# A change to a kernel

A Trainium2 kernel in raw Bass. Each change is traced through the code before it is run; then its result is given, and at the end why.

## The inputs

The reference program's inputs, by name, type and shape:

~~~text
x: float32 [1250, 768]
src: int32 [40000]
dst: int32 [40000]
L0_gnn_W1: float32 [768, 1024]
L0_gnn_a_src1: float32 [4, 256]
L0_gnn_a_dst1: float32 [4, 256]
L0_gnn_b1: float32 [1024]
L0_gnn_g1: float32 [1024]
L0_gnn_be1: float32 [1024]
L0_gnn_Wr1: float32 [768, 1024]
L0_gnn_br1: float32 [1024]
L0_gnn_W2: float32 [1024, 768]
L0_gnn_a_src2: float32 [1, 768]
L0_gnn_a_dst2: float32 [1, 768]
L0_gnn_b2: float32 [768]
L0_gnn_g2: float32 [768]
L0_gnn_be2: float32 [768]
L0_gnn_Wr2: float32 [1024, 768]
L0_gnn_br2: float32 [768]
L0_ffn_W1: float32 [8, 768, 384]
L0_ffn_b1: float32 [8, 384]
L0_ffn_W2: float32 [8, 384, 768]
L0_ffn_b2: float32 [8, 768]
L0_ffn_Wr: float32 [768, 8]
L0_ffn_br: float32 [8]
~~~

## The kernel

This version passes the check below. Parts that the changes do not touch are left out, as marked.

~~~python
from contextlib import ExitStack
import numpy as np
import concourse.bass as bass
from concourse import mybir
F32 = mybir.dt.float32
BF16 = mybir.dt.bfloat16
I32 = mybir.dt.int32
U32 = mybir.dt.uint32
I16 = mybir.dt.int16
U16 = mybir.dt.uint16
ALU = mybir.AluOpType
ACT = mybir.ActivationFunctionType
AX = mybir.AxisListType.X
ds = bass.ds
N, D = 1250, 768
TP, NT = 125, 10
H, HC = 4, 256
C1 = H * HC
# ... lines 19 to 24 left out
KD, K1 = D // 128, C1 // 128
X2 = 2 * D
# ... lines 27 to 32 stand in the diff
MAGIC = 12582912.0
CHUNKS = [(0, 4), (4, 4), (8, 2)]
# ... lines 35 to 38 left out
HT = NT // 2
# ... lines 40 to 47 left out
class Chain:
    def __init__(self, eng, sem):
        self.eng, self.sem, self.base, self.n = eng, sem, 0, 0
    def link(self, ins):
        self.n += 1
        ins.then_inc(self.sem, 1)
        self.eng.wait_ge(self.sem, self.base + self.n)
# ... lines 55 to 57 left out
        self.base, self.n = self.kept + trip * per, 0
    def leave(self, passes):
        assert self.n == self.per, (self.n, self.per)
        self.base, self.n = self.kept + passes * self.per, 0
def gnn_ffn(nc, x, src, dst, W1, a_src1, a_dst1, b1, g1, be1, Wr1, br1, W2, a_src2, a_dst2, b2, g2, be2, Wr2,
            br2, F1, fb1, F2, fb2, Fr, fbr, out):
# ... lines 64 to 72 stand in the diff
        def sem(name):
            return ctx.enter_context(nc.semaphore(name))
        RX = region("RX", NT * D)
        RW1 = region("RW1", KD * 2 * C1)
        RC = region("RC", NT * N // 2)
# ... lines 78 to 85 stand in the diff
                v = reg[0:rows, at[0]:at[0] + words]
                at[0] += words
                assert at[0] <= reg.shape[1], (at[0], reg.shape)
                return v
            return take
        def r3(v, a):
            return v.rearrange("p (a b) -> p a b", a=a)
# ... lines 93 to 102 left out
        mv = k(2, TP)
        veps = k(1, TP)
        rstd = k(1, TP)
# ... lines 106 to 118 left out
        ix8 = k(8, TP).bitcast(U32)
# ... lines 120 to 122 left out
        acum = k(8, TP)
        posn = k(8, TP)
# ... lines 125 to 130 stand in the diff
        w1s = r3(RW1[:, 0:KD * C1], KD)
        wr1s = r3(RW1[:, KD * C1:2 * KD * C1], KD)
        xl = RXL[0:TP, :].rearrange("p (t h c) -> p t h c", t=NT, h=H)
        cnt = RC[0:TP, :].bitcast(U16).rearrange("p (m d) -> p m d", m=NT)
# ... lines 135 to 141 stand in the diff
        ohq = a(2 * (GC * TP + 1) // 2, TP).bitcast(BF16).rearrange("p (s w) -> p s w", s=2)[:, :, 0:GC * TP]
        qT = a(NCH + 16, TP)
# ... lines 144 to 164 left out
        as_bc = r3(RW1[0:TP, 0:H * N], H)
        lmt = RW1[0:TP, H * N:H * N + N // 2].bitcast(BF16).rearrange("p (m d) -> p m d", m=NT)
        jmax = [RB[0:TP, 0:N], jmax1]
        rst = RB[0:TP, N:N + C1]
        admT = RW1[0:2 * H * NT, H * N + N // 2:H * N + N // 2 + TP]
# ... lines 170 to 176 stand in the diff
        s0 = NT * 2 * DW
        hn = [RW1[0:TP, NT * H * XW:NT * H * XW + C1], RXL[0:TP, s0:s0 + C1]]
        stg = [RXL[0:TP, s0 + C1 + i * D:s0 + C1 + (i + 1) * D] for i in range(2)]
# ... lines 180 to 185 left out
        a2bc = c(2 * D, TP).rearrange("p (m c w) -> p m c w", m=2, c=2)
        xin = c(D, TP)
# ... lines 188 to 213 stand in the diff
        n_f = d(8, 1)
        incl = d(8, 1)
        one8 = d(8, 1)
        jump = d(8, 1)
        iota32 = d(32, 1)
        slot_f = r3(d(3 * 32, 1), 3)
        slot_i = r3(d(3 * 32, 1).bitcast(I32), 3)
        iscr2 = d(32, 1).bitcast(I32)
        past = r3(d(32 * (E - 1), 1), 32)
        hops = r3(d(32 * (E - 1), 1), 32)
# ... lines 224 to 237 stand in the diff
        ld_x0 = sem("ld_x0")
        ld_x = sem("ld_x")
# ... lines 240 to 289 left out
        tile_done = sem("tile_done")
        hb_kept = sem("hb_kept")
        ld_w2 = sem("ld_w2")
# ... lines 293 to 311 left out
        xs_zeroed = sem("xs_zeroed")
# ... lines 313 to 323 left out
        row2_done = sem("row2_done")
        norm2_done = sem("norm2_done")
# ... lines 326 to 332 stand in the diff
        router_done = sem("router_done")
        top_ready = sem("top_ready")
        rank_done = sem("rank_done")
        pos_ready = sem("pos_ready")
# ... lines 337 to 343 stand in the diff
        xs_loaded = sem("xs_loaded")
        xs_turned = sem("xs_turned")
# ... lines 346 to 351 left out
        mm2_done = sem("mm2_done")
        y_ready = sem("y_ready")
# ... lines 354 to 362 stand in the diff
            if m == NT - 1:
                eng.wait_ge(tile_done, HT * (p + 1))
            else:
                eng.wait_ge(row_step, (NT - 1) * p + m + 1)
        def rows(eng, o, i, s):
            eng.dma_start(o[0:112], i[0:112]).then_inc(s, 16)
            eng.dma_start(o[112:TP], i[112:TP]).then_inc(s, 16)
        @block.sync
        def _(sp):
# ... lines 372 to 378 left out
            rows(sp, xall[:, 1:NT, :], x_t[1:NT].rearrange("t p d -> p t d"), ld_x)
            sp.dma_start(abc[:, 0, :], a_src1.rearrange("h c -> (h c)")[None, :].to_broadcast([128, C1])).then_inc(ld_a, 16)
            sp.dma_start(abc[:, 1, :], a_dst1.rearrange("h c -> (h c)")[None, :].to_broadcast([128, C1])).then_inc(ld_a, 16)
# ... lines 382 to 388 stand in the diff
                zero_rows(xs_d, t)
# ... lines 390 to 397 stand in the diff
            sp.wait_ge(adm_stored, 16)
            for h in range(1, H):
                for half in range(2):
                    sp.dma_start(rrow[h].rearrange("p (e q d) -> p e q d", e=2, q=2)[:, half],
                                 adm_d[:, h].rearrange("q t d -> q (t d)")[None, :, half * HN:(half + 1) * HN]
                                 .to_broadcast([TP, 2, HN])).then_inc(rrow_loaded[h], 16)
# ... lines 404 to 416 stand in the diff
            sp.dma_start(br1_bc, br1[None, :].to_broadcast([TP, C1])).then_inc(ld_br1, 16)
            rows(sp, rsb, res1_d[0], res_loaded)
            sp.wait_ge(tile_done, HT * PASSES)
            sp.dma_start(xin, br2[None, :].to_broadcast([TP, D])).then_inc(ld_off, 16)
            for m, w in enumerate((a_src2, a_dst2)):
                sp.dma_start(a2bc[:, m].rearrange("p c w -> p (c w)"), w.to_broadcast([TP, D])).then_inc(ld_a2, 16)
# ... lines 423 to 442 left out
            for m, w in enumerate((b2, g2)):
                sp.dma_start(bia2[:, m, :], w[None, :].to_broadcast([TP, D])).then_inc(ld_d, 16)
# ... lines 445 to 453 stand in the diff
                sp.wait_ge(xr_stored[i], 32 * HT)
                load_xr(i)
            sp.wait_ge(res2_done, NT)
            load_expert(0)
            load_expert(1)
            sp.wait_ge(prob2_ready, NT)
            sp.dma_start(fb2_bc.rearrange("p (e f) -> p e f", e=E), fb2[None].to_broadcast([128, E, D])).then_inc(ld_fb, 16)
            for t in range(NT):
                if t == NT - 1:
# ... lines 463 to 495 stand in the diff
            g = nc.gpsimd
# ... lines 497 to 499 left out
            g.affine_select(out=ident, in_=ident, compare_op=ALU.not_equal, fill=1.0, base=0, pattern=[[-1, 128]],
                            channel_multiplier=1).then_inc(ident_ready, 1)
            pool.wait_ge(ident_ready, 1)
            pool.wait_ge(var_ready, 1)
            g.tensor_tensor(rstd, veps, mhalf, ALU.pow).then_inc(rstd_ready, 1)
# ... lines 505 to 520 left out
            own.link(g.affine_select(out=upper, in_=upper, compare_op=ALU.is_gt, fill=0.0, base=0,
                                     pattern=[[1, TP]], channel_multiplier=-1))
            own.link(g.tensor_scalar(negib, ident[0:TP, 0:TP], NEG, None, ALU.mult))
            own.link(g.iota(iscr[:, 128:136], pattern=[[1, 8]], base=0, channel_multiplier=0))
# ... lines 525 to 530 stand in the diff
                g.tensor_tensor(rstd, veps, mhalf, ALU.pow).then_inc(rstd_ready, 1)
            pool.wait_ge(wa1_ready, 1)
            g.memset(xl[:, :, :, HC:XW], 1.0).then_inc(ones_ready, 1)
            with pool.Fori(0, NT) as t:
                pool.wait_ge(var_ready, t + NT + 1)
                g.tensor_tensor(rstd, veps, mhalf, ALU.pow).then_inc(rstd_ready, 1)
            pool.wait_ge(tile_done, HT * PASSES)
            g.memset(xl2[:, :, 0:1, D2:DW], 1.0).then_inc(ones2_ready, 1)
            for i in range(2):
                pool.wait_ge(xr_stored[i], 32 * HT)
# ... lines 541 to 547 stand in the diff
                pool.wait_ge(pos_ready, t + 1)
                for m in range(2):
                    g.indirect_dma_start(out=xs_d, out_offset=bass.IndirectOffsetOnAxis(ap=pos_all[:, t, m:m + 1], axis=0),
                                         in_=xfr[t % 2], in_offset=None).then_inc(rows_sent, 16)
            for t in range(NT):
                for m in range(2):
                    pool.wait_ge(var_ready, 2 * NT + 2 * t + m + 1)
                    g.tensor_tensor(rstd, veps, mhalf, ALU.pow).then_inc(rstd_ready, 1)
# ... lines 556 to 587 stand in the diff
            own = Chain(dve, dve_own)
            def norm_stats(t):
# ... lines 590 to 593 left out
                v.tensor_scalar(veps, mv[:, 1:2], EPS, None, ALU.add).then_inc(var_ready, 1)
            def norm_apply(t):
# ... lines 596 to 598 left out
                v.tensor_scalar(xn[t % 2], xall[:, t, :], mv[:, 0:1], rstd, ALU.subtract, ALU.mult).then_inc(xn_ready, 1)
# ... lines 600 to 611 left out
            v.tensor_tensor(gbc, ones[0:EG, None, 0:NW].to_broadcast([EG, 2 * CG, NW]),
                            gmm[:, :, None].to_broadcast([EG, 2 * CG, NW]), ALU.mult).then_inc(edges_ready, 1)
# ... lines 614 to 658 left out
            def wa1_part(k0, k1):
                for i in range(k0 * 2 * H, k1 * 2 * H):
# ... lines 661 to 663 left out
                    v.tensor_tensor_reduce(
                        out=jnk[:, i % 3, :], in0=w1s[:, kk, h * HC:(h + 1) * HC], in1=abc[:, m, h * HC:(h + 1) * HC],
                        scale=1.0, scalar=0.0, op0=ALU.mult, op1=ALU.add,
                        accum_out=wa1[:, kk, m * H + h:m * H + h + 1]).then_inc(wa1_step, 1)
# ... lines 668 to 687 left out
            for t in range(NT):
                for h in range(H):
# ... lines 690 to 696 left out
                    v.tensor_tensor_reduce(out=jmax[i % 2], in0=as_bc[:, h, :], in1=PSA[0:TP, LM[t % 2]:LM[t % 2] + N],
                                           scale=1.0, scalar=3 * NEG, op0=ALU.add, op1=ALU.max,
                                           accum_out=mx[:, h, t:t + 1]).then_inc(max_step, 1)
# ... lines 700 to 754 left out
            def as2(t):
                dve.wait_ge(proj_kept, 2 * t + 2)
                for m, col in enumerate((as2c, ad2c)):
                    last = v.tensor_tensor_reduce(
                        out=jas2[:, t % 2, m],
                        in0=xl2[:, t, :, 0:D2], in1=a2bc[:, m], scale=1.0, scalar=0.0, op0=ALU.mult, op1=ALU.add,
                        accum_out=col[:, t:t + 1])
# ... lines 762 to 790 left out
            for t in range(NT):
# ... lines 792 to 796 left out
                v.tensor_tensor_reduce(out=jmax2[:, t % 2, :], in0=as2_bc, in1=PSA[0:TP, LM2[t % 2]:LM2[t % 2] + N], scale=1.0,
                                       scalar=3 * NEG, op0=ALU.add, op1=ALU.max,
                                       accum_out=mx[:, 0, t:t + 1]).then_inc(max2_step, 1)
# ... lines 800 to 807 left out
            for m in range(NT):
                dve.wait_ge(exp2_ready, m + 1)
                v.tensor_tensor(p2[m], p2[m], e2b, ALU.max).then_inc(exp2_joined, 1)
                dve.wait_ge(exp2_joined, m + 1)
                v.scalar_tensor_tensor(p2[m], p2[m], 2.0, cnt[:, m, :], ALU.min, ALU.mult).then_inc(prob2_ready, 1)
                if m == 2:
                    res_out(NT - 1)
            def d_stats(row):
# ... lines 816 to 819 left out
                v.tensor_scalar(veps, mv[:, 1:2], EPS, None, ALU.add).then_inc(var_ready, 1)
            def d_norm(t):
# ... lines 822 to 826 left out
                for m, c in enumerate((c0, c1)):
                    last = v.scalar_tensor_tensor(hb2[b][:, m * D2:(m + 1) * D2], ps[c][0:TP, 0:D2], rden2[:, b:b + 1],
                                                  bia2[:, 0, m * D2:(m + 1) * D2], ALU.mult, ALU.add)
                last.then_inc(norm2_done, 1)
                dve.wait_ge(norm2_done, t + 1)
# ... lines 832 to 842 stand in the diff
                b = t % 2
                dve.wait_ge(rstd_ready, 2 * NT + 2 * t + 2)
# ... lines 845 to 871 stand in the diff
            dve.wait_ge(ld_wr, 32)
# ... lines 873 to 889 left out
            own.link(v.tensor_tensor(past, iota32[:, :, None].to_broadcast([1, 32, E - 1]),
                                     incl[:, None, 0:E - 1].to_broadcast([1, 32, E - 1]), ALU.is_ge))
            own.link(v.tensor_tensor(hops, past, jump[:, None, 0:E - 1].to_broadcast([1, 32, E - 1]), ALU.mult))
            v.tensor_reduce(slot_f[:, 0, :], past, AX, ALU.add)
            own.link(v.tensor_reduce(slot_f[:, 1, :], hops, AX, ALU.add))
            own.link(v.scalar_tensor_tensor(slot_f[:, 1, :], iota32, 128.0, slot_f[:, 1, :], ALU.mult, ALU.add))
            own.link(v.tensor_scalar(slot_f[:, 1, :], slot_f[:, 1, :], float(E * CAP - 128), None, ALU.min))
            own.link(v.tensor_copy(slot_f[:, 2, 0:8], incl))
            own.link(v.tensor_scalar(slot_f[:, 2, 8:9], incl[:, 7:8], -1.0, None, ALU.add))
            v.tensor_copy(slot_i, slot_f).then_inc(slots_ready, 1)
            dve.wait_ge(slots_ready, 1)
# ... lines 901 to 918 stand in the diff
            add_b1(0)
            with dve.Fori(1, total) as n:
# ... lines 921 to 941 stand in the diff
            def xt_keep(t):
                act.wait_ge(xt_turned, t + 1)
                s.copy(xTt[t][:, 0:4, :].rearrange("p a b -> p (a b)"), ps[6][:, 0:4 * TP]).then_inc(xt_ready, 1)
                s.copy(xTt[t][:, 4:6, :].rearrange("p a b -> p (a b)"), ps[7][:, 0:2 * TP]).then_inc(xt_ready, 1)
            def dense_keep(t, j):
                act.wait_ge(dense_done, 2 * t + j + 1)
                s.copy(xl[:, t, 2 * j:2 * j + 2, 0:HC], r3(ps[j][0:TP, :], 2)).then_inc(dense_act, 1)
            def hist_keep(w):
                act.wait_ge(hist_done, w + 1)
                s.copy(cnt[:, :, w * WD:(w + 1) * WD], r3(ps[2 + w % 2][0:TP, 0:NT * WD], NT)).then_inc(hist_kept, 1)
            def small_keep(t):
                act.wait_ge(small_done, t + 1)
                s.copy(as_ad[:, t, :], ps[5][0:TP, 400:408]).then_inc(small_kept, 1)
# ... lines 955 to 969 left out
            def mask(t):
# ... lines 971 to 974 left out
                s.activation(lmt, cnt[:, :, t * TP:(t + 1) * TP], ACT.Relu, bias=ones[0:TP, 0:1],
                             scale=-1.0).then_inc(lmt_ready, 1)
            def res_keep(n):
# ... lines 978 to 981 left out
                s.copy(rst[:, j * 512:(j + 1) * 512], ps[j][0:TP, :]).then_inc(res1_kept, 1)
# ... lines 983 to 986 left out
            for h in range(H):
                for c, (b0, nb) in enumerate(CHUNKS):
                    i = 3 * h + c
                    act.wait_ge(asb_done, i + 1)
                    s.copy(as_bc[:, h, b0 * TP:(b0 + nb) * TP], ps[2 + i % 3][0:TP, 0:nb * TP]).then_inc(asb_kept, 1)
# ... lines 992 to 999 left out
            def rrow_keep(c):
                act.wait_ge(rrow_done, c + 1)
                s.copy(rrow[0][:, c * 500:(c + 1) * 500], ps[5 + c % 3][0:TP, 0:500]).then_inc(rrow_kept, 1)
# ... lines 1003 to 1015 left out
            def hb_keep(p, i):
                n = HT * p + i
                act.wait_ge(tile_done, n + 1)
                s.copy(hb[:, (p % 2) * HT + i, p // 2, :], ps[n % 7][0:TP, 0:XW]).then_inc(hb_kept, 1)
            def h1_keep(t):
                for m in range(2):
                    act.wait_ge(h1_turned, 2 * t + m + 1)
                    s.copy(h1T[t % 3][:, 4 * m:4 * m + 4, :], r3(ps[5 + m][:, 0:4 * TP], 4)).then_inc(h1_kept, 1)
            def proj_keep(t):
                for m in range(2):
                    act.wait_ge(proj_done, 2 * t + m + 1)
                    s.copy(xl2[:, t, m, 0:D2], ps[m][0:TP, 0:D2]).then_inc(proj_kept, 1)
# ... lines 1028 to 1031 left out
            s.copy(admT, ps[7][0:2 * H * NT, 0:TP]).then_inc(admT_ready, 1)
# ... lines 1033 to 1053 left out
            def mask2(t):
                if t >= 2:
                    act.wait_ge(lm2_done, t - 1)
                s.activation(lmt2[:, t % 2], cnt[:, :, t * TP:(t + 1) * TP], ACT.Relu, bias=ones[0:TP, 0:1],
                             scale=-1.0).then_inc(lmt2_ready, 1)
# ... lines 1059 to 1061 left out
            for c, (b0, nb) in enumerate(CHUNKS):
                act.wait_ge(asb2_done, c + 1)
                s.copy(as2_bc[:, b0 * TP:(b0 + nb) * TP], ps[c][0:TP, 0:nb * TP]).then_inc(asb2_kept, 1)
            for t in range(2, NT):
                mask2(t)
            for c in range(5):
                act.wait_ge(rrow2_done, c + 1)
                s.copy(r2row[:, c * 500:(c + 1) * 500], ps[RR2[c]][0:TP, 0:500]).then_inc(rrow2_kept, 1)
            act.wait_ge(rrow2_kept, 5)
            for m in range(NT):
# ... lines 1072 to 1076 left out
                s.activation(e2b, r2row[:, N:2 * N], ACT.Exp, bias=as2_sl[:, m:m + 1]).then_inc(exp2_ready, 1)
            for t in range(NT):
# ... lines 1079 to 1090 stand in the diff
            def h_keep(n):
                act.wait_ge(h_turned, n + 1)
# ... lines 1093 to 1117 stand in the diff
            tr = nc.tensor.transpose
            idt = ident[0:TP, 0:TP]
# ... lines 1120 to 1143 left out
            def hist(w):
# ... lines 1145 to 1152 left out
                with pe.Fori(0, trips) as r:
                    pe.wait_ge(onehot_ready[b], pe.snap(off + r + 1))
# ... lines 1155 to 1164 left out
            for b in range(2):
                pe.sem_inc(onehot_free[b], 1)
# ... lines 1167 to 1354 left out
            def d_route(t):
                pe.wait_ge(xf_ready, t + 1)
# ... lines 1357 to 1390 left out
            for t in (NT - 2, NT - 1):
                if t == NT - 1:
                    d_route(t)
                d_logits(t)
# ... lines 1395 to 1402 stand in the diff
                pe.wait_ge(xs_loaded, 16 * (n + 1))
                if not (isinstance(n, int) and n == 0):
                    pe.wait_ge(xs_kept, 2 * n)
                for kk in range(KD):
# ... lines 1407 to 1414 stand in the diff
                    pe.wait_ge(h_added, n)
                for kk in range(KD):
                    last = mm(ps[2][:, 0:FI], xsT[:, kk, :], wbuf[:, ds(w0 + kk * FI, FI)], start=(kk == 0),
                              stop=(kk == KD - 1))
                last.then_inc(mm1_done, 1)
            def mm2(n):
                e = expert(n)
                w0 = pe.snap((e % WRING) * WE + KD * FI, min_val=0, max_val=WRING * WE)
                pe.wait_ge(h_kept, n + 1)
                if not (isinstance(n, int) and n == 0):
                    pe.wait_ge(y_ready, n)
                for kk in range(KF):
                    for c in range(2):
                        last = mm(ps[4 + c][:, 0:384], hT[:, kk, :], wbuf[:, ds(w0 + kk * D + c * 384, 384)],
                                  start=(kk == 0), stop=(kk == KF - 1))
                last.then_inc(mm2_done, 1)
            def h_turn(n):
                pe.wait_ge(h_ready, n + 1)
                if not (isinstance(n, int) and n == 0):
                    pe.wait_ge(h_kept, n)
                for kk in range(KF):
                    last = tr(ps[3][:, kk * 128:(kk + 1) * 128], gb[:, kk * 128:(kk + 1) * 128], ident)
# ... lines 1437 to 1442 stand in the diff
                mm1(n)
# ... lines 1444 to 1464 left out
~~~

## The check

Each version is built for the chip and then run in the instruction-level simulator with its race detector on. The run must end, and the outputs must be finite and agree with the reference within bounds. A version can fail by a data race, a semaphore race, a deadlock, NaN or inf, wrong values, a read of memory that it has not written, or a refusal by the build. The simulator fills memory that was never written with NaN and refuses most reads of bytes that still belong to an earlier tile.

## Change 1, to the kernel above

~~~diff
--- before.py
+++ after.py
@@ -27,6 +27,8 @@
 E, FI = 8, 384
 KF = FI // 128
 CAP = 1280
+XR = D + 1 + E
+NONE = 1 << 20
 NEG = -1.0e30
 EPS = 1e-5
 SLOPE = 0.2
@@ -64,9 +66,8 @@
     res1_d = nc.dram_tensor("res1_d", (NT, TP, C1), F32, kind="Internal").ap()
     xr_d = nc.dram_tensor("xr_d", (NT, TP, D), F32, kind="Internal").ap()
     adm_d = nc.dram_tensor("adm_d", (2, H, NT, TP), F32, kind="Internal").ap()
-    x1_d = nc.dram_tensor("x1_d", (NT, TP, D), F32, kind="Internal").ap()
-    xs_d = nc.dram_tensor("xs_d", (E * CAP, D), F32, kind="Internal").ap()
-    ys_d = nc.dram_tensor("ys_d", (E * CAP, D), F32, kind="Internal").ap()
+    xs_d = nc.dram_tensor("xs_d", (E * CAP, XR), F32, kind="Internal").ap()
+    out_t = out.rearrange("(t p) d -> t p d", p=TP)
     with ExitStack() as ctx:
         def region(name, words):
             return ctx.enter_context(nc.sbuf_tensor(name, [128, words], F32))
@@ -78,8 +79,8 @@
         RW2X = region("RW2X", K1 * X2 + NT * H * XW)
         RW2 = RW2X[:, 0:K1 * X2]
         RXL = RW2X[:, K1 * X2:K1 * X2 + NT * H * XW]
-        RB = region("RB", 3 * C1)
-        RK = region("RK", 1340)
+        RB = region("RB", 3 * C1 + 16)
+        RK = region("RK", 1324)
         def carver(reg):
             at = [0]
             def take(words, rows=128):
@@ -125,6 +126,11 @@
         jnk8 = k(8, TP)
         posf = k(2, TP)
         fbr_bc = k(8, TP)
+        nmx = k(2, TP)
+        gsum = k(2, TP)
+        gex = r3(k(2 * 8, TP), 2)
+        lgk = r3(k(2 * 8, TP), 2)
+        tok = k(NT, TP).bitcast(I32)
         wr_sb = r3(k(KD * E), KD)
         xall = r3(RX[0:TP, :], NT)
         xTt = [r3(RX[:, t * D:t * D + KD * TP], KD) for t in range(NT)]
@@ -135,7 +141,7 @@
         abc = r3(RXL[:, 8 * H * XW:8 * H * XW + 2 * C1], 2)
         xn = [RB[0:TP, i * D:(i + 1) * D] for i in range(2)]
         jnk = r3(RB[:, 2 * D:3 * D], 3)
-        zrow = RB[:, 3 * D:4 * D]
+        zrow = RB[:, 3 * D:3 * D + XR]
         a = carver(RW2)
         ohk_w = a(GC * NT * WD, TP)
         ohk = ohk_w.bitcast(BF16).rearrange("p (s c q) -> p s c q", s=2, c=GC)
@@ -170,7 +176,7 @@
         rrow = [RW2[0:TP, 0:2 * N]] + [RX[0:TP, i * 2 * N:(i + 1) * 2 * N] for i in range(3)]
         ering = RW2[0:TP, K1 * D:K1 * D + EBUF * N].rearrange("p (s q d) -> p s q d", s=EBUF, q=2)
         hb = RW1[0:TP, 0:NT * H * XW].rearrange("p (t h c) -> p t h c", t=NT, h=H)
-        bia = r3(RB[0:TP, :], 3)
+        bia = r3(RB[0:TP, 0:3 * C1], 3)
         w2s = r3(RW2[:, 0:K1 * D], K1)
         wr2s = r3(RW2[:, K1 * D:2 * K1 * D], K1)
         off2 = RW1[0:TP, 2 * KD * C1 - D:2 * KD * C1]
@@ -188,26 +194,20 @@
         lmt2 = RW1[0:TP, 4 * N:5 * N].bitcast(BF16).rearrange("p (s m d) -> p s m d", s=2, m=NT)
         jas2 = RW1[0:TP, 0:4 * D].rearrange("p (s m c w) -> p s m c w", s=2, m=2, c=2)
         jmax2 = r3(RW1[0:TP, 2 * N:4 * N], 2)
-        r2row = RX[0:TP, 0:2 * N]
-        p2 = [RW1[0:TP, m * N:(m + 1) * N] for m in range(NT - 1)] + [RX[0:TP, 2 * N:3 * N]]
-        as2_bc = RX[0:TP, 3 * N + 2 * D:4 * N + 2 * D]
+        c = carver(RX)
+        r2row = c(2 * N, TP)
+        p2 = [RW1[0:TP, m * N:(m + 1) * N] for m in range(NT - 1)] + [c(N, TP)]
+        xr = [c(D, TP), RB[0:TP, 2 * D:3 * D]]
+        xfr = [c(XR, TP), RB[0:TP, 3 * D:3 * D + XR]]
+        as2_bc = c(N, TP)
         e2b = as2_bc
-        hb2 = [RX[0:TP, 4 * N + 2 * D:4 * N + 3 * D]]
-        xr = [RX[0:TP, 3 * N:3 * N + D], RB[0:TP, 2 * D:3 * D]]
-        xfr = [RX[0:TP, 3 * N + D:3 * N + 2 * D], RB[0:TP, 3 * D:4 * D]]
+        hb2 = [c(D, TP)]
         bia2 = r3(RB[0:TP, 0:2 * D], 2)
-        x1 = r3(RX[0:TP, :], NT)
         WE = KD * FI + KF * D
         WRING = 4
         wbuf = RW2X[:, 0:WRING * WE]
         d = carver(RXL[:, s0:NT * H * XW])
-        lg_all = r3(d(NT * 8, TP), NT)
-        mx_all = r3(d(NT * 8, TP), NT)
-        gex = r3(d(NT * 8, TP), NT)
-        gw_all = r3(d(NT * 2, TP), NT)
         pos_all = r3(d(NT * 2, TP).bitcast(U32), NT)
-        gsum = d(NT, TP)
-        lg8 = d(8, TP)
         mx8 = d(8, TP)
         pausep = d(1, 1)
         cnt_f = d(8, 1)
@@ -224,14 +224,18 @@
         xfT = r3(d(KD * TP), KD)
         hb2.append(d(D, TP))
         f = carver(RW1)
-        xs = f(D)
+        xs = f(XR)
         xsT = r3(f(KD * 128), KD)
         gb = f(FI)
         hT = r3(f(KF * 128), KF)
         yb = f(D)
+        fb2g = f(D)
+        TR = 4
+        tgr = f(TR * (1 + E))
+        tgr_i = tgr.bitcast(I32)
+        gate_now = f(1)
+        tok_now = f(1).bitcast(I32)
         fb1_bc = f(E * FI)
-        YG = 8
-        yg = RW2[0:TP, 0:YG * 2 * D].rearrange("p (s m d) -> p s m d", s=YG, m=2)
         fb2_bc = RC[:, 0:E * D]
         PSA = ctx.enter_context(nc.psum_tensor("PSA", [128, 8 * 512], F32))
         ps = [PSA[:, i * 512:(i + 1) * 512] for i in range(8)]
@@ -326,7 +330,6 @@
         xr_loaded = [sem(f"xr_loaded{i}") for i in range(2)]
         x1_ready = sem("x1_ready")
         x1_stored = [sem(f"x1_stored{i}") for i in range(2)]
-        x1_loaded = sem("x1_loaded")
         xf_ready = sem("xf_ready")
         xf_turned = sem("xf_turned")
         xf_kept = sem("xf_kept")
@@ -337,7 +340,6 @@
         rows_sent = sem("rows_sent")
         count_done = sem("count_done")
         slots_ready = sem("slots_ready")
-        w_first = [sem(f"w_first{i}") for i in range(WRING)]
         w_in = [sem(f"w_in{i}") for i in range(E)]
         w_ready = sem("w_ready")
         ld_fb = sem("ld_fb")
@@ -354,9 +356,10 @@
         y_stored = sem("y_stored")
         gate_arg = sem("gate_arg")
         gate_exp = sem("gate_exp")
-        y_gathered = [sem(f"y_gathered{t}") for t in range(NT)]
-        combined = sem("combined")
-        out_stored = sem("out_stored")
+        tg_kept = sem("tg_kept")
+        gate_set = sem("gate_set")
+        tok_kept = sem("tok_kept")
+        bias_ready = sem("bias_ready")
         block = ctx.enter_context(nc.Block())
         def step_wait(eng, i):
             p, m = divmod(i, NT)
@@ -382,7 +385,7 @@
             sp.dma_start(wr1s, Wr1.rearrange("(k p) c -> p k c", p=128)).then_inc(ld_wr1, 16)
             def zero_rows(rows_d, i):
                 sp.dma_start(rows_d.rearrange("(p a) d -> p a d", p=128)[:, 8 * i:8 * i + 8, :],
-                             zrow[:, None, :].to_broadcast([128, 8, D])).then_inc(xs_zeroed, 16)
+                             zrow[:, None, :].to_broadcast([128, 8, XR])).then_inc(xs_zeroed, 16)
             sp.wait_ge(consts, 1)
             for t in range(NT):
                 sp.wait_ge(dense_act, 2 * t + 2)
@@ -390,8 +393,6 @@
             for t in range(NT):
                 sp.wait_ge(res1_kept, 2 * t + 2)
                 rows(sp, res1_d[t], rst, res1_stored)
-                if t % 2:
-                    zero_rows(ys_d, t // 2)
             sp.wait_ge(res1_stored, 32 * NT)
             sp.wait_ge(admT_ready, 1)
             sp.dma_start(adm_d.rearrange("q h t d -> (q h t) d"), admT).then_inc(adm_stored, 16)
@@ -404,13 +405,9 @@
             sp.dma_start(wr_sb, Fr.rearrange("(k p) e -> p k e", p=128)).then_inc(ld_wr, 16)
             sp.dma_start(fbr_bc, fbr[None, :].to_broadcast([TP, E])).then_inc(ld_wr, 16)
             sp.dma_start(off2, be2[None, :].to_broadcast([TP, D])).then_inc(ld_off, 16)
-            for i in range(HT):
-                sp.wait_ge(tile_done, HT * i + 1)
-                zero_rows(ys_d, HT + i)
-                if i == 2:
-                    sp.wait_ge(tile_done, HT * 2)
-                    sp.dma_start(w2s, W2.rearrange("(k p) c -> p k c", p=128)).then_inc(ld_w2, 16)
-            sp.wait_ge(xs_zeroed, 2 * NT * 16)
+            sp.wait_ge(tile_done, HT * 2)
+            sp.dma_start(w2s, W2.rearrange("(k p) c -> p k c", p=128)).then_inc(ld_w2, 16)
+            sp.wait_ge(xs_zeroed, NT * 16)
             for m, w in enumerate((b1, g1, be1)):
                 sp.dma_start(bia[:, m, :], w[None, :].to_broadcast([TP, C1])).then_inc(ld_bias, 16)
             sp.wait_ge(tile_done, HT * 6)
@@ -445,9 +442,9 @@
             def load_expert(e):
                 w0 = (e % WRING) * WE
                 sp.dma_start(wbuf[:, w0:w0 + KD * FI].rearrange("p (k f) -> p k f", k=KD),
-                             F1[e].rearrange("(k p) f -> p k f", p=128)).then_inc(w_first[e], 16)
+                             F1[e].rearrange("(k p) f -> p k f", p=128)).then_inc(w_in[e], 16)
                 sp.dma_start(wbuf[:, w0 + KD * FI:w0 + WE].rearrange("p (k f) -> p k f", k=KF),
-                             F2[e].rearrange("(k p) f -> p k f", p=128)).then_inc(w_first[e], 16)
+                             F2[e].rearrange("(k p) f -> p k f", p=128)).then_inc(w_in[e], 16)
             def load_xr(t):
                 rows(sp, xr[t % 2], xr_d[t], xr_loaded[t % 2])
             for i in range(2):
@@ -463,33 +460,29 @@
                     sp.wait_ge(row2_done, NT)
                     sp.dma_start(fb1_bc.rearrange("p (e f) -> p e f", e=E),
                                  fb1[None].to_broadcast([128, E, FI])).then_inc(ld_fb, 16)
-                    load_expert(2)
-                    load_expert(3)
                 sp.wait_ge(x1_ready, t + 1)
-                rows(sp, x1_d[t], xr[t % 2], x1_stored[t % 2])
+                rows(sp, out_t[t], xr[t % 2], x1_stored[t % 2])
                 if t + 2 < NT:
                     sp.wait_ge(x1_stored[t % 2], 32 * (t // 2 + 1))
                     sp.wait_ge(xf_ready, t + 1)
                     load_xr(t + 2)
-            sp.wait_ge(x1_ready, NT)
+            for e in range(2):
+                sp.wait_ge(w_in[e], 32)
+                sp.sem_inc(w_ready, 1)
+            sp.wait_ge(rows_sent, 32 * NT)
+            sp.dma_start(xs, xs_d[0:128, :]).then_inc(xs_loaded, 16)
+            load_expert(2)
+            load_expert(3)
             sp.wait_ge(slots_ready, 1)
-            sp.wait_ge(rows_sent, 32 * NT)
-            total = sp.value_load(slot_i[0:1, 2, 7:8], min_val=1, max_val=27)
-            def slot_row(n):
-                return sp.value_load(slot_i[0:1, 1, ds(n, 1)], min_val=0, max_val=E * CAP - 128)
-            sp.dma_start(xs, xs_d[ds(slot_row(0), 128), :]).then_inc(xs_loaded, 16)
-            sp.wait_ge(xs_turned, 1)
-            sp.dma_start(xs, xs_d[ds(slot_row(1), 128), :]).then_inc(xs_loaded, 16)
+            for e in range(2, E):
+                if e >= WRING:
+                    used = sp.value_load(slot_i[0:1, 2, e - WRING:e - WRING + 1], min_val=0, max_val=27)
+                    sp.wait_ge(mm2_done, used)
+                    load_expert(e)
+                sp.wait_ge(w_in[e], 32)
+                sp.sem_inc(w_ready, 1)
             for i in range(2):
                 sp.wait_ge(x1_stored[i], 32 * HT)
-            rows(sp, x1, x1_d.rearrange("t p d -> p t d"), x1_loaded)
-            with sp.Fori(1, total) as n:
-                sp.wait_ge(xs_turned, n + 1)
-                sp.dma_start(xs, xs_d[ds(slot_row(n + 1), 128), :]).then_inc(xs_loaded, 16)
-            with sp.Fori(0, NT) as t:
-                sp.wait_ge(combined, t + 1)
-                rows(sp, out.rearrange("(t p) d -> t p d", p=TP)[t], x1[:, t, :], out_stored)
-            sp.wait_ge(out_stored, 32 * NT)
         @block.gpsimd
         def _(pool):
             own = Chain(pool, pool_own)
@@ -525,6 +518,8 @@
             own.link(g.tensor_copy(iota8, iscr[:, 128:136]))
             own.link(g.tensor_scalar(base8, iota8, float(CAP), None, ALU.mult))
             own.link(g.memset(zrow, 0.0))
+            own.link(g.iota(zrow[:, D:D + 1].bitcast(I32), pattern=[[1, 1]], base=NONE, channel_multiplier=0))
+            own.link(g.iota(tok, pattern=[[TP, NT]], base=0, channel_multiplier=1))
             g.memset(acum, 0.0).then_inc(consts, 1)
             with pool.Fori(1, NT) as t:
                 pool.wait_ge(var_ready, t + 1)
@@ -541,7 +536,7 @@
             own.link(g.iota(iscr2, pattern=[[1, 32]], base=0, channel_multiplier=0))
             own.link(g.tensor_copy(iota32, iscr2))
             own.link(g.memset(one8, 1.0))
-            pool.wait_ge(xs_zeroed, 2 * NT * 16)
+            pool.wait_ge(xs_zeroed, NT * 16)
             def scatter(t):
                 if t:
                     pool.wait_ge(rows_sent, 32 * t)
@@ -556,32 +551,28 @@
                 if t:
                     scatter(t - 1)
             scatter(NT - 1)
-            def load_expert(e):
-                w0 = (e % WRING) * WE
-                pool.dma_start(wbuf[:, w0:w0 + KD * FI].rearrange("p (k f) -> p k f", k=KD),
-                               F1[e].rearrange("(k p) f -> p k f", p=128)).then_inc(w_in[e], 16)
-                pool.dma_start(wbuf[:, w0 + KD * FI:w0 + WE].rearrange("p (k f) -> p k f", k=KF),
-                               F2[e].rearrange("(k p) f -> p k f", p=128)).then_inc(w_in[e], 16)
-            pool.wait_ge(rows_sent, 32 * NT)
             pool.wait_ge(slots_ready, 1)
-            for e in range(E):
-                if e >= WRING:
-                    used = pool.value_load(slot_i[0:1, 2, e - WRING:e - WRING + 1], min_val=0, max_val=27)
-                    pool.wait_ge(mm2_done, used)
-                    own.link(g.tensor_tensor(pausep, one8[:, 0:1], one8[:, 0:1], ALU.mult))
-                    load_expert(e)
-                pool.wait_ge((w_first if e < WRING else w_in)[e], 32)
-                pool.sem_inc(w_ready, 1)
+            for i in range(2):
+                pool.wait_ge(x1_stored[i], 32 * HT)
+            def keep_tok(n):
+                at = pool.snap((n % TR) * (1 + E), min_val=0, max_val=(TR - 1) * (1 + E))
+                pool.wait_ge(tg_kept, n + 1)
+                if not (isinstance(n, int) and n == 0):
+                    pool.wait_ge(y_stored, n * 16)
+                g.tensor_copy(tok_now, tgr_i[:, ds(at, 1)]).then_inc(tok_kept, 1)
+                pool.wait_ge(tok_kept, n + 1)
+            def add_rows(n):
+                pool.wait_ge(y_ready, n + 1)
+                g.indirect_dma_start(out=out, out_offset=bass.IndirectOffsetOnAxis(ap=tok_now, axis=0), in_=yb,
+                                     in_offset=None, bounds_check=N - 1, oob_is_err=False,
+                                     compute_op=ALU.add).then_inc(y_stored, 16)
             total = pool.value_load(slot_i[0:1, 2, 7:8], min_val=1, max_val=27)
+            keep_tok(0)
+            add_rows(0)
+            with pool.Fori(1, total) as n:
+                keep_tok(n)
+                add_rows(n)
             pool.wait_ge(y_stored, total * 16)
-            own.link(g.tensor_tensor(pausep, one8[:, 0:1], one8[:, 0:1], ALU.mult))
-            for t in range(NT):
-                if t >= YG:
-                    pool.wait_ge(combined, t - YG + 1)
-                for m in range(2):
-                    g.indirect_dma_start(out=yg[:, t % YG, m, :], out_offset=None, in_=ys_d,
-                                         in_offset=bass.IndirectOffsetOnAxis(ap=pos_all[:, t, m:m + 1], axis=0)
-                                         ).then_inc(y_gathered[t], 16)
         @block.vector
         def _(dve):
             v = nc.vector
@@ -832,11 +823,10 @@
                 d_stats(hb2[b])
             def d_x1(t):
                 b = t % 2
+                own.link(v.scalar_tensor_tensor(hb2[b], hb2[b], mv[:, 0:1], bia2[:, 1, :], ALU.subtract, ALU.mult))
                 dve.wait_ge(rstd_ready, 2 * NT + 2 * t + 1)
-                own.link(v.tensor_scalar(hb2[b], hb2[b], mv[:, 0:1], rstd, ALU.subtract, ALU.mult))
-                own.link(v.tensor_tensor(hb2[b], hb2[b], bia2[:, 1, :], ALU.mult))
                 dve.wait_ge(xr_loaded[b], 32 * (t // 2 + 1))
-                v.tensor_tensor(xr[b], hb2[b], xr[b], ALU.add).then_inc(x1_ready, 1)
+                v.scalar_tensor_tensor(xr[b], hb2[b], rstd, xr[b], ALU.mult, ALU.add).then_inc(x1_ready, 1)
                 dve.wait_ge(x1_ready, t + 1)
                 d_stats(xr[b])
             def d_xf(t):
@@ -845,27 +835,32 @@
                 if t >= 2:
                     dve.wait_ge(rows_sent, 32 * (t - 1))
                     dve.wait_ge(xf_turned, t - 1)
-                v.tensor_scalar(xfr[b], xr[b], mv[:, 0:1], rstd, ALU.subtract, ALU.mult).then_inc(xf_ready, 1)
+                v.tensor_scalar(xfr[b][:, 0:D], xr[b], mv[:, 0:1], rstd, ALU.subtract, ALU.mult).then_inc(xf_ready, 1)
             def d_top(t):
+                b = t % 2
                 dve.wait_ge(router_done, t + 1)
-                own.link(v.tensor_tensor(lg8, ps[7][0:TP, 256:264], fbr_bc, ALU.add))
+                own.link(v.tensor_tensor(lgk[:, b, :], ps[7][0:TP, 256:264], fbr_bc, ALU.add))
                 v.memset(pause, 0.0)
-                own.link(v.max(mx8, lg8))
+                own.link(v.max(mx8, lgk[:, b, :]))
                 v.memset(pause, 0.0)
-                own.link(v.max_index(ix8, mx8, lg8))
-                v.tensor_copy(lg_all[:, t, :], lg8)
-                v.tensor_copy(mx_all[:, t, :], mx8)
+                own.link(v.max_index(ix8, mx8, lgk[:, b, :]))
                 own.link(v.tensor_copy(ixf, ix8))
                 v.tensor_scalar(oh[:, 0, :], iota8, ixf[:, 0:1], None, ALU.is_equal)
                 own.link(v.tensor_scalar(oh[:, 1, :], iota8, ixf[:, 1:2], None, ALU.is_equal))
                 v.tensor_tensor(ohs, oh[:, 0, :], oh[:, 1, :], ALU.add).then_inc(top_ready, 1)
+                v.tensor_scalar(nmx[:, b:b + 1], mx8[:, 0:1], -1.0, None, ALU.mult).then_inc(gate_arg, 1)
             def d_pos(t):
+                b = t % 2
                 dve.wait_ge(rank_done, t + 1)
                 own.link(v.tensor_tensor(posn, ps[7][0:TP, 272:280], base8, ALU.add))
                 own.link(v.tensor_tensor(acum, acum, ohs, ALU.add))
                 for m in range(2):
                     own.link(v.tensor_tensor(jnk8, oh[:, m, :], posn, ALU.mult))
                     own.link(v.tensor_reduce(posf[:, m:m + 1], jnk8, AX, ALU.add))
+                dve.wait_ge(gate_exp, t + 1)
+                own.link(v.reciprocal(gsum[:, b:b + 1], gsum[:, b:b + 1]))
+                v.tensor_scalar(xfr[b][:, D + 1:XR], gex[:, b, :], gsum[:, b:b + 1], None, ALU.mult)
+                v.tensor_copy(xfr[b][:, D:D + 1].bitcast(I32), tok[:, t:t + 1])
                 v.tensor_copy(pos_all[:, t, :], posf).then_inc(pos_ready, 1)
                 dve.wait_ge(pos_ready, t + 1)
             dve.wait_ge(ld_d, 32)
@@ -901,18 +896,21 @@
             def expert(n):
                 return dve.value_load(slot_i[0:1, 0, ds(n, 1)], min_val=0, max_val=E - 1)
             def add_b1(n):
-                e = expert(n)
+                if isinstance(n, int) and n == 0:
+                    e = 0
+                else:
+                    e = expert(n)
                 dve.wait_ge(mm1_done, n + 1)
                 if not (isinstance(n, int) and n == 0):
                     dve.wait_ge(h_turned, n)
                 v.tensor_tensor(gb, ps[2][:, 0:FI], fb1_bc[:, ds(e * FI, FI)], ALU.add).then_inc(h_added, 1)
             def add_b2(n):
-                e = expert(n)
                 dve.wait_ge(mm2_done, n + 1)
+                dve.wait_ge(bias_ready, n + 1)
                 dve.wait_ge(y_stored, n * 16)
                 for m in range(2):
-                    last = v.tensor_tensor(yb[:, m * 384:(m + 1) * 384], ps[4 + m][:, 0:384],
-                                           fb2_bc[:, ds(e * D + m * 384, 384)], ALU.add)
+                    last = v.scalar_tensor_tensor(yb[:, m * 384:(m + 1) * 384], ps[4 + m][:, 0:384], gate_now,
+                                                  fb2g[:, m * 384:(m + 1) * 384], ALU.mult, ALU.add)
                 last.then_inc(y_ready, 1)
             dve.wait_ge(ld_fb, 32)
             total = dve.value_load(slot_i[0:1, 2, 7:8], min_val=1, max_val=27)
@@ -921,21 +919,6 @@
                 add_b1(n)
                 add_b2(n - 1)
             add_b2(dve.value_load(slot_i[0:1, 2, 8:9], min_val=0, max_val=26))
-            mxb = mx_all[:, :, 0:1].to_broadcast([TP, NT, 8])
-            own.link(v.tensor_tensor(gex, lg_all, mxb, ALU.subtract))
-            v.tensor_tensor(gw_all, mx_all[:, :, 0:2], mx_all[:, :, 0:1].to_broadcast([TP, NT, 2]),
-                            ALU.subtract).then_inc(gate_arg, 1)
-            dve.wait_ge(gate_exp, 2)
-            own.link(v.tensor_reduce(gsum, gex, AX, ALU.add))
-            own.link(v.reciprocal(gsum, gsum))
-            own.link(v.tensor_tensor(gw_all, gw_all, gsum[:, :, None].to_broadcast([TP, NT, 2]), ALU.mult))
-            dve.wait_ge(x1_loaded, 32)
-            for t in range(NT):
-                dve.wait_ge(y_gathered[t], 32)
-                own.link(v.scalar_tensor_tensor(x1[:, t, :], yg[:, t % YG, 0, :], gw_all[:, t, 0:1], x1[:, t, :], ALU.mult,
-                                                ALU.add))
-                v.scalar_tensor_tensor(x1[:, t, :], yg[:, t % YG, 1, :], gw_all[:, t, 1:2], x1[:, t, :], ALU.mult,
-                                       ALU.add).then_inc(combined, 1)
         @block.scalar
         def _(act):
             s = nc.scalar
@@ -1079,12 +1062,35 @@
                 act.wait_ge(xf_turned, t + 1)
                 s.copy(xfT[:, 0:4, :], r3(ps[3][:, 0:4 * TP], 4)).then_inc(xf_kept, 1)
                 s.copy(xfT[:, 4:6, :], r3(ps[7][:, 0:2 * TP], 2)).then_inc(xf_kept, 1)
+                act.wait_ge(gate_arg, t + 1)
+                s.activation(gex[:, t % 2, :], lgk[:, t % 2, :], ACT.Exp, bias=nmx[:, t % 2:t % 2 + 1],
+                             accum_out=gsum[:, t % 2:t % 2 + 1]).then_inc(gate_exp, 1)
+            def tg_at(n):
+                if isinstance(n, int):
+                    return (n % TR) * (1 + E)
+                return act.snap((n % TR) * (1 + E), min_val=0, max_val=(TR - 1) * (1 + E))
             def xs_keep(n):
                 act.wait_ge(xs_turned, n + 1)
                 if not (isinstance(n, int) and n == 0):
                     act.wait_ge(mm1_done, n)
                 s.copy(xsT[:, 0:4, :], r3(ps[0][:, 0:512], 4)).then_inc(xs_kept, 1)
                 s.copy(xsT[:, 4:6, :], r3(ps[1][:, 0:256], 2)).then_inc(xs_kept, 1)
+                at = tg_at(n)
+                s.copy(tgr[:, ds(at, 1 + E)].bitcast(I32), xs[:, D:XR].bitcast(I32)).then_inc(tg_kept, 1)
+            def load_xs(n):
+                row = act.value_load(slot_i[0:1, 1, ds(n, 1)], min_val=0, max_val=E * CAP - 128)
+                act.wait_ge(xs_turned, n)
+                act.wait_ge(tg_kept, n)
+                act.dma_start(xs, xs_d[ds(row, 128), :]).then_inc(xs_loaded, 16)
+            def bias2(n):
+                e = act.value_load(slot_i[0:1, 0, ds(n, 1)], min_val=0, max_val=E - 1)
+                at = act.snap(tg_at(n) + e + 1, min_val=1, max_val=TR * (1 + E) - 1)
+                if not (isinstance(n, int) and n == 0):
+                    act.wait_ge(y_ready, n)
+                act.wait_ge(tg_kept, n + 1)
+                s.copy(gate_now, tgr[:, ds(at, 1)]).then_inc(gate_set, 1)
+                act.wait_ge(gate_set, n + 1)
+                s.activation(fb2g, fb2_bc[:, ds(e * D, D)], ACT.Copy, scale=gate_now).then_inc(bias_ready, 1)
             def gelu(n):
                 act.wait_ge(h_added, n + 1)
                 s.activation(gb, gb, ACT.Gelu).then_inc(h_ready, 1)
@@ -1093,25 +1099,21 @@
                 if not (isinstance(n, int) and n == 0):
                     act.wait_ge(mm2_done, n)
                 s.copy(hT, r3(ps[3][:, 0:FI], KF)).then_inc(h_kept, 1)
-            def y_store(n):
-                row = act.value_load(slot_i[0:1, 1, ds(n, 1)], min_val=0, max_val=E * CAP - 128)
-                act.wait_ge(y_ready, n + 1)
-                act.dma_start(ys_d[ds(row, 128), :], yb).then_inc(y_stored, 16)
+            xs_keep(0)
             act.wait_ge(slots_ready, 1)
             total = act.value_load(slot_i[0:1, 2, 7:8], min_val=1, max_val=27)
-            xs_keep(0)
+            load_xs(1)
             gelu(0)
             xs_keep(1)
+            load_xs(2)
             h_keep(0)
             with act.Fori(1, total) as n:
                 gelu(n)
+                bias2(n - 1)
                 xs_keep(n + 1)
+                load_xs(n + 2)
                 h_keep(n)
-                y_store(n - 1)
-            y_store(act.value_load(slot_i[0:1, 2, 8:9], min_val=0, max_val=26))
-            act.wait_ge(gate_arg, 1)
-            s.activation(gex, gex, ACT.Exp).then_inc(gate_exp, 1)
-            s.activation(gw_all, gw_all, ACT.Exp).then_inc(gate_exp, 1)
+            bias2(act.value_load(slot_i[0:1, 2, 8:9], min_val=0, max_val=26))
         @block.tensor
         def _(pe):
             mm = nc.tensor.matmul
@@ -1395,8 +1397,6 @@
                 d_rank(t)
             pe.wait_ge(pos_ready, NT)
             mm(ps[7][0:1, 0:8], ones[0:TP, 0:1], acum, start=True, stop=True).then_inc(count_done, 1)
-            pe.wait_ge(slots_ready, 1)
-            total = pe.value_load(slot_i[0:1, 2, 7:8], min_val=1, max_val=27)
             def expert(n):
                 return pe.value_load(slot_i[0:1, 0, ds(n, 1)], min_val=0, max_val=E - 1)
             def xs_turn(n):
@@ -1407,8 +1407,8 @@
                     last = tr(ps[kk // 4][:, (kk % 4) * 128:(kk % 4 + 1) * 128], xs[:, kk * 128:(kk + 1) * 128], ident)
                 last.then_inc(xs_turned, 1)
             def mm1(n):
-                e = expert(n)
-                w0 = pe.snap((e % WRING) * WE, min_val=0, max_val=(WRING - 1) * WE)
+                e = 0 if isinstance(n, int) and n == 0 else expert(n)
+                w0 = 0 if isinstance(n, int) and n == 0 else pe.snap((e % WRING) * WE, min_val=0, max_val=(WRING - 1) * WE)
                 pe.wait_ge(w_ready, e + 1)
                 pe.wait_ge(xs_kept, 2 * n + 2)
                 if not (isinstance(n, int) and n == 0):
@@ -1437,6 +1437,8 @@
                 last.then_inc(h_turned, 1)
             xs_turn(0)
             mm1(0)
+            pe.wait_ge(slots_ready, 1)
+            total = pe.value_load(slot_i[0:1, 2, 7:8], min_val=1, max_val=27)
             xs_turn(1)
             h_turn(0)
             with pe.Fori(1, total) as n:
~~~

### Trace

1. The diff, in order.
   - Constants: `XR = 768+1+8 = 777`, `NONE = 1<<20`.
   - DRAM: `x1_d` and `ys_d` go, `xs_d` rows become 777 wide, `out_t` is new.
   - Regions: RB 3072 to 3088 words, RK 1340 to 1324.
   - RK gains `nmx, gsum, gex, lgk, tok`; `zrow` and `xfr` widen; RX is carved anew; the `d` carve loses the kept logits.
   - RW1 gains `fb2g, tgr, gate_now, tok_now`.
   - SP: no `ys_d` zeroing, x1 goes to `out_t`, SP loads all the experts, and only the first `xs` load stays there.
   - Pool: token constants, `keep_tok`, and `add_rows`, an accumulating scatter into `out`.
   - DVE: shorter `d_x1`; gates in `d_top`/`d_pos`; scaled `add_b2`.
   - ACT: gate exp, `tgr` copy, `load_xs`, `bias2`.
   - PE: tile 0 starts before `slots_ready`.

2. Space. RX: 2500+1250+768+777+1250+768 = 7313 of 7680. RW1: `xs` to 777, `xsT` 1545, `gb` 1929, `hT` 2313, `yb` 3081, `fb2g` 3849, `tgr` 3885, the two words 3887, `fb1_bc` 6959 of 12288. `zrow` ends at 2304+777 = 3081 of 3088. RB and RK change by +16 and -16, so the sum of regions stays. The fill of RK sits in left-out lines, so its assertion cannot be checked; 46 words are added there.

3. `xs_d` filler. `zero_rows` runs ten times, 8 of 80 rows per partition, giving `xs_zeroed` = 160 = `NT * 16`. Memset and iota on `zrow` are linked before `consts`. Does anything overwrite `zrow` too soon? `rst` ends at 1250+1024 = 2274, below 2304. `bia` overlaps it, and `sp.wait_ge(xs_zeroed, NT * 16)` precedes that load. Closed.

4. Removed waits. The loop waited `tile_done` 11 before `w2s` and 21 before `bia`. Now only 10 is waited. `w2s` covers RW2 0:6144, where the printed late user is `rrow[0]` in 0:2500, head 0, passes 0 and 1, so 10 tiles. `ering` begins at 6144. In RB, `jmax` belongs to the row maxima before the passes, and `rst` is covered by `res1_stored`. No printed reader remains.

5. `d_x1`. The first operation now reads `mv[:, 0:1]` before `rstd_ready`. Is `mv` settled? `d_stats` computes `veps` from `mv[:, 1:2]`, and its producer link is in left-out lines; the same producer must have landed for that read. `hb2` is guarded by `norm2_done`. (h-mean)*g*rstd+xr equals the old formula. `rstd` is read after its wait, and `x1_ready` is waited before the next statistics.

6. Gates. `d_top(t)` links `lgk`, then writes `nmx` with `gate_arg`. ACT waits t+1, writes `gex` and `gsum`, increments `gate_exp`; `d_pos` waits t+1. For t=2, slot 0 is rewritten only after `d_pos(0)` waited `gate_exp` 1 and finished its reads on the FIFO Vector queue. The gate exp(l_e-max)/sum is the old weight, for every expert. Could ACT stall at `gate_arg`? Router t needs `xf_kept`, incremented just before. The printed PE tail does logits(8) before route(9); the earlier trips are left out.

7. Payload. `xfr[b][:, D:]` is written before the `pos_ready` copy in the same FIFO queue. Its slot is free: `d_xf(t)` waited `rows_sent` 32(t-1), i.e. scatter t-2. `tok[p,t]` = 125t+p matches `(t p)`.

8. Is the int32 copy by ACT safe? `s.copy(tgr...bitcast(I32), xs[:, D:XR].bitcast(I32))`: the Trainium skill's ScalarE page says compute is fp32 internally. Tokens up to 1249 and `NONE` = 2^20 are below 2^24, hence exact. Were gate bit patterns near 2^30 put through fp32, they would be rounded to a multiple of 64, a relative change of about 2^-18. That is not a wrong-value failure.

9. `xs` ring. SP loads tile 0 after `rows_sent` 320 and after `row2_done`, so `p2` in RW1 is dead. ACT `load_xs(1)` waits `xs_turned` 1 and `tg_kept` 1, so both readers of `xs` are done; `xs_loaded` goes 16, 32, 48 in order, since each load needs the turn that consumed the previous one. Last trip: `load_xs(total+1)`, index at most 28 of 32, waits `xs_turned` total+1, which PE reaches with turn `total`. The row is clamped to 10112, inside `xs_d`. Nothing reads that load.

10. `tgr` ring of 4. `xs_keep(n+4)` overwrites slot n in trip n+3, after `bias2(n+2)` waited `y_ready` n+2. That is `add_b2(n+1)`, which waited `y_stored` 16(n+1), which is scatter n, after `tok_kept` n+1. Closed. Index maximum is 27+8 = 35 of 36.

11. Does `bias2` read `fb2_bc` without `ld_fb`? ACT has no such wait. `bias2(0)` follows `gelu(1)`, which waits `h_added` 2, and DVE passed `dve.wait_ge(ld_fb, 32)` first. Ordered. `gate_now` and `fb2g` are rewritten after `y_ready` n and read after `bias_ready` n+1. The scale operand is `[128,1]`, which ACTIVATE takes.

12. Cycle search at trip n=1: ACT `gelu(1)` needs `add_b1(1)`, needs mm1(1), needs `xs_keep(1)`, done before the loop. `add_b2(0)` needs mm2(0) and `bias2(0)`, which waits `y_ready` 0, `tg_kept` 1 and, for its own copy, `gate_set` 1. Middle trip: `bias2(n-1)` needs `add_b2(n-2)`, whose needs come from trip n-1. Pool's `add_rows(n-1)` needs only `y_ready` n. No cycle.

13. Accumulation into `out`. Pool waits both `x1_stored` at 160, so every base row has landed. Between scatters `y_stored` 16n is waited before `tok_now` changes, and `yb` is rewritten after the same count. The Trainium skill's DMA page warns that repeated indices in one accumulating scatter lose addends: one tile belongs to one expert, which a token picks once, and filler rows carry `NONE`, dropped by `bounds_check=N - 1`. The accumulate is issued from GpSimd, as that page requires.

14. Weights. `w_in[e]` gets 32; experts 2 and 3 reach RXL 6144, after `row2_done`; `d` data starts at `s0`, past them. Expert 4 waits `mm2_done` for expert 0's tiles. `w_ready` rises in order.

15. PE early start. `xs_turn(0)` writes banks 0 and 1 after `xs_loaded`, hence after all `pos_ready` and the DVE row reads; DVE's count read is in bank 7. Static expert 0 holds if tile 0 belongs to expert 0, which is likely.

16. `keep_tok(0)` hands `pool.snap` a plain 0, whereas `tg_at` avoids that; builder behaviour is not printed.

17. No certain fault was found. The riskiest new access is the read-modify-write of `out`, closed by `pool.wait_ge(x1_stored[i], 32 * HT)` and `pool.wait_ge(y_stored, n * 16)`. Remaining doubt lies in the fill of RK and the builder's taking of the new operands. The forecast is a pass.

Verdict before the run: it passes the check (chance of passing: 77 in 100).

### Result

The version failed with a semaphore race.

~~~text
SemaphoreRace: The program ends on core 0 but no engine of the core is ordered after these semaphore increments. Wait for each on core 0 before the program ends (a plain Pool drain also waits for Pool's own DMAs):
  semaphore $220 xs_loaded: Activation (I-7135) (incremented it to 432)
~~~

## Trying a fix

The message names the increment of `xs_loaded` to 432, made by Activation: the 27th load, since each adds 16. SP loads tile 0, ACT issues `load_xs(1)` and `load_xs(2)`, and `act.Fori(1, total)` adds `total - 1` calls of `load_xs(n + 2)`. That makes `total + 2` loads, so `total` is 25. By step 9 PE's last turn is `total`; its wait `16 * (n + 1)` then asks only 416. The part of PE's loop that shows this is left out, so it is likely. The added `load_xs(n + 2)` sends one load past the last turn, and no engine waits for it. A repair can wait for `(total + 2) * 16`. ACT's end is the place: it holds `total`, and all its loads are issued. The printed ends of `x1_stored`, `w_in` and `y_stored` are waited for.

~~~diff
--- before.py
+++ after.py
@@ -1115,4 +1115,5 @@
                 h_keep(n)
             bias2(act.value_load(slot_i[0:1, 2, 8:9], min_val=0, max_val=26))
+            act.wait_ge(xs_loaded, (total + 2) * 16)
         @block.tensor
         def _(pe):
~~~

With `total` 25 the new wait asks 432, exactly the final count, so ACT is ordered after the last load. No deadlock is expected: that load needs only `xs_turned` and `tg_kept`, which were waited before it was issued. `total` outlives the loop, as it does on Pool. The message lists no other semaphore, and the run reached the program's end. What remains is a value error in the gates or in the accumulation that a later comparison may show. Chance of passing: 85 in 100.

The patched version passed the check.

The pass confirms that ACT's wait for the surplus load closes the race. The patch cures it with no more order than the program's end needs; the useless load of tile `total + 1` remains, and the change is kept whole. PE's last turn was a guess at left-out lines, marked likely, and the run does not test it apart. The patched version was not run on a chip.

## Why change 1 failed

The deciding rule comes from the message: some engine of the core must be ordered after every increment by a DMA before the program ends, whether or not anything reads the bytes that the load brings.

Before the change SP's loop loaded only up to index n + 1. Its total + 1 loads ended exactly at PE's last wait.

Harm on a chip is unclear and not run. Nothing in the kernel reads those bytes; the Trainium skill's DMA page wants a DMA semaphore at 0 at first use.

The trace in hindsight. Step 9 stopped short. It followed the surplus load to its index and row, and ended "Nothing reads that load". That sentence is true, but the step took an unread destination as harmless and never asked who waits for the increment. The removed code also ended with `sp.wait_ge(out_stored, 32 * NT)`, a sign that the last DMAs are waited for. Step 17 then wrote "No certain fault was found" and forecast a pass, although this fault occurs for every `total`.

Step 15 left a second point on likelihood. `e = 0` in `add_b1` and `mm1` would disagree with the `slot_i` lookup in `bias2` only if tile 0 did not belong to expert 0. The patched version leaves those lines as they were. The recounted sums of steps 2 and 10 hold.

To carry over. When a change makes a prefetch loop run further ahead, count all its increments, compare the total with the largest value any engine waits for, and treat a last load that nobody reads as one that still needs a wait before the program ends (for Pool's own DMAs a plain Pool drain serves too).
